# SBUF placement of the two transposed-probability buffers in a hand-synchronised attention and ternary-FFN kernel

A Trainium2 kernel in raw Bass for eight cores, reviewed for correctness before it was run.

## The reference

~~~python
import numpy as np
import jax
import jax.numpy as jnp
def _softmax(x, axis=-1):
    return jax.nn.softmax(x, axis=axis)
def _gelu(x):
    return jax.nn.gelu(x, approximate=True)
def _silu(x):
    return jax.nn.silu(x)
def _sigmoid(x):
    return jax.nn.sigmoid(x)
def _layernorm(x, axis=-1, eps=1e-5):
    m = jnp.mean(x, axis=axis, keepdims=True)
    v = jnp.var(x, axis=axis, keepdims=True)
    return (x - m) / jnp.sqrt(v + eps)
def _scatter_add(tgt, idx, src, axis=0):
    return tgt.at[idx].add(src)
def _segment_sum(src, seg, n):
    return jax.ops.segment_sum(src, seg, n)
kernel_name = 'mk_seq_preln_d1_jaxref_1024_600205'
def setup_inputs(seed: int = 0):
    np.random.seed(seed)
    _w = jnp.asarray
    def _L0_attn_setup():
        import jax, jax.numpy as jnp
        import numpy as np
        MAX_DISTANCE = 10
        BIAS_SCALE = 0.01
        def distance_bias(seq_len, dtype):
            pos = jnp.arange(seq_len, dtype=dtype)
            d = jnp.abs(pos[None, :] - pos[:, None])
            return jnp.clip(d, 0, MAX_DISTANCE) * BIAS_SCALE
        key = jax.random.key(seed)
        k1, k2 = jax.random.split(key)
        B, S, D_IN, D_OUT = (4, 2048, 1024, 1024)
        x = jax.random.normal(k1, (B, S, D_IN), dtype=jnp.float32)
        W = jax.random.normal(k2, (D_OUT, D_IN), dtype=jnp.float32) * (1.0 / np.sqrt(D_IN))
        b = jnp.zeros((D_OUT,), dtype=jnp.float32)
        return {'x': x, 'W': W, 'b': b}
    _L0_attn_in = _L0_attn_setup()
    def _L0_ffn_setup():
        import jax, jax.numpy as jnp
        import numpy as np
        EPS = 1e-05
        @jax.custom_vjp
        def ste_quantize(w):
            scale = jnp.maximum(jnp.mean(jnp.abs(w)), EPS)
            return jnp.clip(jnp.round(w / scale), -1.0, 1.0)
        def _ste_fwd(w):
            return (ste_quantize(w), None)
        def _ste_bwd(_, g):
            return (g,)
        ste_quantize.defvjp(_ste_fwd, _ste_bwd)
        key = jax.random.key(seed)
        k1, k2 = jax.random.split(key)
        x = jax.random.normal(k1, (8, 8192, 1024), dtype=jnp.float32)
        weight = jax.random.normal(k2, (1024, 1024), dtype=jnp.float32) * 0.02
        return {'x': x, 'weight': weight}
    _L0_ffn_in = _L0_ffn_setup()
    _d = {
        "L0_attn_x": _L0_attn_in["x"],
        "L0_attn_W": _L0_attn_in["W"],
        "L0_attn_b": _L0_attn_in["b"],
        "L0_ffn_weight": _L0_ffn_in["weight"],
    }
    _x0 = _d["L0_attn_x"]
    _d["L0_attn_x"] = jax.random.normal(jax.random.fold_in(jax.random.key(seed), 1), (8, 4096, 1024), dtype=_x0.dtype)
    del _x0
    return _d
def reference(L0_attn_x, L0_attn_W, L0_attn_b, L0_ffn_weight):
    def _L0_attn_ref(x, W, b):
        import jax, jax.numpy as jnp
        import numpy as np
        MAX_DISTANCE = 10
        BIAS_SCALE = 0.01
        def distance_bias(seq_len, dtype):
            pos = jnp.arange(seq_len, dtype=dtype)
            d = jnp.abs(pos[None, :] - pos[:, None])
            return jnp.clip(d, 0, MAX_DISTANCE) * BIAS_SCALE
        f = jnp.einsum('bsd,hd->bsh', x, W) + b
        e = jnp.einsum('bih,bjh->bij', f, f) + distance_bias(x.shape[1], f.dtype)[None]
        attn = jax.nn.softmax(e, axis=-1)
        a = jnp.einsum('bij,bjh->bih', attn, f)
        return a
    def _L0_ffn_ref(x, weight):
        import jax, jax.numpy as jnp
        import numpy as np
        EPS = 1e-05
        @jax.custom_vjp
        def ste_quantize(w):
            scale = jnp.maximum(jnp.mean(jnp.abs(w)), EPS)
            return jnp.clip(jnp.round(w / scale), -1.0, 1.0)
        def _ste_fwd(w):
            return (ste_quantize(w), None)
        def _ste_bwd(_, g):
            return (g,)
        ste_quantize.defvjp(_ste_fwd, _ste_bwd)
        w_ternary = ste_quantize(weight)
        scale = jnp.maximum(jnp.mean(jnp.abs(weight)), EPS)
        return jnp.einsum('bsi,oi->bso', x, w_ternary * scale)
    x = L0_attn_x
    x = x + _L0_attn_ref(_layernorm(x, axis=-1), L0_attn_W, L0_attn_b)
    x = x + _L0_ffn_ref(_layernorm(x, axis=-1), L0_ffn_weight)
    return x
~~~

## The kernel before

This version failed with a data race:

~~~text
RaceCondition: Single-core race (core 0)
WRITE(pTb_31_73) without proper synchronization with prior op READ(fT_1_43) which is PE instruction #2087, but this WRITE is only synchronized with PE instructions through #2073.
Prior Instruction I-2404 :  PE Matmult out=[dt.float32@pb3_set:[[512, 128], [1, 512]]] in=[dt.bfloat16@fT_1_43_set+22272:[[32768, 128], [1, 512]], dt.bfloat16@fT_1_43_set+24192:[[32768, 128], [1, 128]]] start_tensor_calc=False stop_tensor_calc=False tile_size=(128, 128) tile_position=(0, 0) 
Current Instruction I-9845 : ACT TensorCopy out=[dt.bfloat16@pTb_31_73_set+1024:[[4096, 128], [1, 1024]]] in=[dt.bfloat16@pt1_set:[[1024, 128], [1, 1024]]]  update:S[act]++1
~~~

~~~python
import contextlib
import numpy as np
import concourse.bass as bass
import concourse.mybir as mybir
from concourse.bass_utils import run_bass_kernel_spmd
F32 = mybir.dt.float32
BF16 = mybir.dt.bfloat16
AF = mybir.ActivationFunctionType
ALU = mybir.AluOpType
AXX = mybir.AxisListType.X
P = 128
D = 1024
NH = D // P
S = 4096
NST = S // P
NCH = S // 512
EPS = 1e-5
MAXD = 10
BSCALE = 0.01
BWID = P + MAXD - 1
EPITCH = S + P
KiB = 1024
ARENA = 16512
ARENA_END = 229344
class Queue:
    def __init__(self, name, sem, chained):
        self.name = name
        self.sem = sem
        self.chained = chained
        self.n = 0
        self.ops = []
    def op(self, fn, *waits):
        self.n += 1
        self.ops.append((fn, waits, (self.sem, self.n), 1, None))
        return (self.sem, self.n)
    def dma(self, slot, fn, *waits):
        slot.v += 16
        self.ops.append((fn, waits, (slot.sem, slot.v), 16, None))
        return (slot.sem, slot.v)
    def last(self):
        return (self.sem, self.n)
    def emit(self, eng):
        seen = {}
        done = 0
        def wait(tok):
            sem, v = tok
            if v <= 0 or seen.get(sem.name, 0) >= v:
                return
            seen[sem.name] = v
            eng.wait_ge(sem, v)
        for fn, waits, post, amt, _ in self.ops:
            for tok in waits:
                if tok is not None:
                    wait(tok)
            if self.chained and amt == 1 and done:
                wait((self.sem, done))
            inst = fn(eng, wait)
            inst.then_inc(post[0], amt)
            if amt == 1:
                done = post[1]
class Slot:
    def __init__(self, sem):
        self.sem = sem
        self.v = 0
def build_nc():
    nc = bass.Bass("TRN2", target_bir_lowering=False,
                   detect_race_conditions=False)
    x_d = nc.dram_tensor("x", [S, D], F32, kind="ExternalInput").ap()
    wt_d = nc.dram_tensor("wt", [D, D], F32, kind="ExternalInput").ap()
    b_d = nc.dram_tensor("b", [D], F32, kind="ExternalInput").ap()
    ft_d = nc.dram_tensor("ft", [D, D], F32, kind="ExternalInput").ap()
    out_d = nc.dram_tensor("out", [S, D], F32, kind="ExternalOutput").ap()
    es_d = nc.dram_tensor("escr", [S, EPITCH], F32, kind="Internal").ap()
    with contextlib.ExitStack() as ctx:
        bank = [ctx.enter_context(nc.psum_tensor(f"pb{i}", [P, 512], F32))
                for i in range(6)]
        tbank = [ctx.enter_context(nc.psum_tensor(f"pt{i}", [P, 1024], BF16))
                 for i in range(2)]
        nviews = [0]
        def at(off, cols, dt, tag):
            nviews[0] += 1
            h = nc.alloc_sbuf_tensor_at(f"{tag}_{nviews[0]}", [P, cols], dt,
                                        offset=ARENA + off)
            size = cols * (4 if dt == F32 else 2)
            assert ARENA + off + size <= ARENA_END, (tag, off, size)
            return h[:, :]
        R_FT = 0
        R_F = 64 * KiB
        R_WT = 128 * KiB
        R_CM = 144 * KiB
        R_LN = 160 * KiB
        R_ER = 176 * KiB
        R_XB = 184 * KiB
        R_PT0 = 196 * KiB
        R_MISC = 204 * KiB
        fT = at(R_FT, NH * S, BF16, "fT")
        f_sb = at(R_F, NST * D, BF16, "f")
        wst = [at(R_F + (16 + 2 * i) * 2 * KiB, NH * P, F32, f"wst{i}")
               for i in range(NH)]
        WT = at(R_WT, NH * D, BF16, "WT")
        cmax = at(R_CM, S, F32, "cmax")
        lnb = [at(R_LN + i * 2 * KiB, D, BF16, f"lnb{i}") for i in range(2)]
        ln1T = at(R_LN + 4 * KiB, NH * 512, BF16, "ln1T")
        NER = 4
        ering = [at(R_ER + i * 2 * KiB, 512, F32, f"er{i}")
                 for i in range(NER)]
        xb = [at(R_XB + i * 4 * KiB, D, F32, f"xb{i}") for i in range(3)]
        xb.append(at(R_LN + 12 * KiB, D, F32, "xb3"))
        p31 = at(R_F + 28 * 2 * KiB, S, BF16, "p31")
        wqT = at(R_WT, NH * D, BF16, "wqT")
        eB = [at(R_LN, S, F32, "eB0"), at(R_FT, S, F32, "eB1"),
              at(R_FT + 16 * KiB, S, F32, "eB2")]
        p_sb = at(R_FT + 32 * KiB, S, BF16, "p")
        pT = [at(R_PT0, S, BF16, "pTa"),
              at(R_FT + 40 * KiB, S, BF16, "pTb")]
        xres = [at(R_FT + (48 + 4 * i) * KiB, D, F32, f"xres{i}")
                for i in range(2)]
        outb = at(R_FT + 56 * KiB, D, F32, "outb")
        ln2 = at(R_FT + 60 * KiB, D, BF16, "ln2")
        ln2T = at(R_FT + 62 * KiB, D, BF16, "ln2T")
        out1 = [at(R_ER + i * 4 * KiB, D, F32, f"o1{i}") for i in range(2)]
        acc = at(R_XB, 16 * P, F32, "acc")
        mo = [R_MISC]
        def misc(cols, dt, tag):
            o = (mo[0] + 31) // 32 * 32
            mo[0] = o + cols * (4 if dt == F32 else 2)
            return at(o, cols, dt, tag)
        idb = misc(P, BF16, "idb")
        idf = misc(P, F32, "idf")
        band = misc(BWID, F32, "band")
        tmp = misc(P, F32, "tmp")
        rm = misc(NST * 9, F32, "rm")
        negm = misc(NST, F32, "negm")
        lrow = misc(NST, F32, "lrow")
        b_sb = misc(NH, F32, "bsb")
        st = misc(64, F32, "st")
        def col(c, n=1):
            return st[:, c:c + n]
        BST, MV, STD, RSTD = 0, 24, 28, 30
        EPSC, ZERO, ONE2 = 32, 33, 34
        SCALE, HTH, NHTH, TOT = 36, 37, 38, 39
        RL, ABS8, ROWB = 40, 44, 52
        def mksem(name):
            return ctx.enter_context(nc.semaphore(name))
        PE = Queue("tensor", mksem("pe"), False)
        DVE = Queue("vector", mksem("dve"), True)
        ACT = Queue("scalar", mksem("act"), True)
        POOL = Queue("gpsimd", mksem("pool"), True)
        SP = Queue("sync", mksem("sp"), False)
        sl_x = [Slot(mksem(f"dx{i}")) for i in range(4)]
        sl_w = [Slot(mksem(f"dw{i}")) for i in range(NH)]
        sl_b = Slot(mksem("db"))
        sl_e = [Slot(mksem(f"de{i}")) for i in range(NER)]
        sl_e31 = [Slot(mksem(f"df{i}")) for i in range(8)]
        sl_row = [Slot(mksem(f"dr{i}")) for i in range(3)]
        sl_col = [Slot(mksem(f"dc{i}")) for i in range(3)]
        sl_res = [Slot(mksem(f"ds{i}")) for i in range(2)]
        sl_o = Slot(mksem("do"))
        POOL.op(lambda e, w: e.iota(
            tmp[:, :], [[1, P]], channel_multiplier=0,
            allow_small_or_imprecise_dtypes=True))
        POOL.op(lambda e, w: e.iota(
            band[:, :], [[1, BWID]], channel_multiplier=0,
            allow_small_or_imprecise_dtypes=True))
        t_iota = POOL.op(lambda e, w: e.iota(
            col(ROWB), [[1, 1]], base=0, channel_multiplier=1,
            allow_small_or_imprecise_dtypes=True))
        t_b = POOL.dma(sl_b, lambda e, w: e.dma_start(
            b_sb[:, :], b_d.rearrange("(c p) -> p c", p=P),
            allow_slow_non_contiguous=True))
        t_cm0 = POOL.op(lambda e, w: e.memset(cmax[:, :], -3.0e38))
        DVE.op(lambda e, w: e.memset(col(EPSC), EPS))
        DVE.op(lambda e, w: e.memset(col(ZERO), 0.0))
        t_const = DVE.op(lambda e, w: e.memset(col(ONE2, 2), 1.0))
        t_idf = DVE.op(lambda e, w: e.tensor_scalar(
            idf[:, :], tmp[:, :], col(ROWB), None, ALU.is_equal), t_iota)
        t_idb = DVE.op(lambda e, w: e.tensor_copy(idb[:, :], idf[:, :]))
        def emit_band():
            DVE.op(lambda e, w: e.tensor_scalar(
                band[:, :], band[:, :], col(ROWB), -float(MAXD - 1),
                ALU.subtract, ALU.add))
            DVE.op(lambda e, w: e.tensor_scalar(
                fband2[:, :], band[:, :], -1.0, float(MAXD),
                ALU.mult, ALU.add))
            DVE.op(lambda e, w: e.tensor_scalar_add(
                band[:, :], band[:, :], float(MAXD)))
            DVE.op(lambda e, w: e.tensor_tensor(
                band[:, :], band[:, :], fband2[:, :], ALU.min))
            return DVE.op(lambda e, w: e.tensor_scalar(
                band[:, :], band[:, :], 0.0, -BSCALE, ALU.max, ALU.mult))
        fband2 = at(R_ER, BWID, F32, "band2")
        def t_warm(e, w, n=24):
            inst = None
            for _ in range(n):
                inst = e.matmul(bank[0][:, 0:P], idf[:, :], idf[:, :],
                                start=True, stop=True)
            return inst
        PE.op(t_warm, t_idf)
        tfree = [None, None]
        tcount = [0]
        def tpack(srcs, waits, evac_q, dst, dst3, evac_waits):
            i = tcount[0] % 2
            tcount[0] += 1
            tb = tbank[i]
            def pe(e, w):
                inst = None
                for k, s_ in enumerate(srcs):
                    inst = e.transpose(tb[:, k * P:(k + 1) * P], s_, idb[:, :])
                return inst
            tp = PE.op(pe, tfree[i], t_idb, *waits)
            src = tb[:, 0:len(srcs) * P]
            if dst3:
                src = src.rearrange("p (c x) -> p c x", c=len(srcs))
            if evac_q is DVE:
                ev = DVE.op(lambda e, w: e.tensor_copy(dst, src), tp,
                            *evac_waits)
            else:
                ev = ACT.op(lambda e, w: e.copy(dst, src), tp, *evac_waits)
            tfree[i] = ev
            return tp, ev
        x_tok = {}
        apply_tok = {}
        xtr_tok = {}
        ln1T_tok = {}
        rstd_tok = {}
        fproj_pe = {}
        def x_load(s):
            w = apply_tok.get(s - 4)
            x_tok[s] = SP.dma(sl_x[s % 4], lambda e, w_: e.dma_start(
                xb[s % 4][:, :], x_d[s * P:(s + 1) * P, :]), w)
        def ln_rstd(src, k, *waits):
            b0 = BST + 12 * k
            DVE.op(lambda e, w: e.bn_stats(col(b0, 6), src[:, 0:512]), *waits)
            DVE.op(lambda e, w: e.bn_stats(col(b0 + 6, 6), src[:, 512:1024]))
            t = DVE.op(lambda e, w: e.bn_aggr(col(MV + 2 * k, 2),
                                              col(b0, 12)))
            ACT.op(lambda e, w: e.activation(
                col(STD + k), col(MV + 2 * k + 1), AF.Ln, bias=col(EPSC),
                scale=1.0), t, t_const)
            return ACT.op(lambda e, w: e.activation(
                col(RSTD + k), col(STD + k), AF.Exp, bias=col(ZERO),
                scale=-0.5))
        def ln_stats(s):
            rstd_tok[s] = ln_rstd(xb[s % 4], s % 2, x_tok[s])
        def ln_apply(s):
            k = s % 2
            apply_tok[s] = DVE.op(lambda e, w: e.tensor_scalar(
                lnb[k][:, :], xb[s % 4][:, :], col(MV + 2 * k),
                col(RSTD + k), ALU.subtract, ALU.mult),
                rstd_tok[s], xtr_tok.get(s - 2))
            if s + 4 < NST:
                x_load(s + 4)
        def xtrans(s, q=None):
            k, pos = s % 2, s % 4
            dst = ln1T.rearrange("p (c x) -> p c x", c=NH)[
                :, :, pos * P:(pos + 1) * P]
            srcs = [lnb[k][:, j * P:(j + 1) * P] for j in range(NH)]
            xtr_tok[s], ln1T_tok[s] = tpack(
                srcs, [apply_tok[s]], q or ACT, dst, True,
                [fproj_pe.get(s // 4 - 1)])
        cast_tok = {}
        fT_tok = {}
        fbank_free = [None, None]
        def w_load(h):
            sl_w[h].tok = SP.dma(sl_w[h], lambda e, w: e.dma_start(
                wst[h].rearrange("p (c x) -> p c x", c=NH),
                wt_d[:, h * P:(h + 1) * P].rearrange("(c p) x -> p c x", p=P)))
        def w_cast(h):
            cast_tok[h] = POOL.op(lambda e, w: e.tensor_copy(
                WT[:, h * D:(h + 1) * D], wst[h][:, :]), sl_w[h].tok)
        def fproj(c, h):
            bk = bank[4 + h % 2]
            def pe(e, w):
                inst = None
                for dc in range(NH):
                    inst = e.matmul(
                        bk[:, :], WT[:, h * D + dc * P:h * D + (dc + 1) * P],
                        ln1T[:, dc * 512:(dc + 1) * 512],
                        start=(dc == 0), stop=(dc == NH - 1))
                return inst
            tp = PE.op(pe, fbank_free[h % 2], cast_tok[h],
                       *[ln1T_tok[4 * c + i] for i in range(4)])
            fproj_pe[c] = tp
            base = h * S + c * 512
            fT_tok[(c, h)] = fbank_free[h % 2] = ACT.op(
                lambda e, w: e.activation(
                    fT[:, base:base + 512], bk[:, :], AF.Identity,
                    bias=b_sb[:, h:h + 1], scale=1.0), tp, t_b)
        f_tok = {}
        def ftrans(s, *waits):
            srcs = [fT[:, h * S + s * P:h * S + (s + 1) * P]
                    for h in range(NH)]
            _, f_tok[s] = tpack(srcs, [fT_tok[(s // 4, NH - 1)]], ACT,
                                f_sb[:, s * D:(s + 1) * D], False,
                                list(waits))
        ecount = [0]
        ebank_free = [None] * 4
        er_count = [0]
        er_free = [(None, None)] * NER
        store_toks = {}
        nq_of = {}
        e_last_dve = {}
        e_last_pe = [None]
        def egroup(I, q):
            hi = I - 4 * q
            lo = max(0, hi - 3)
            n = (hi - lo + 1) * P
            c0 = lo * P
            i = ecount[0] % 4
            ecount[0] += 1
            bk = bank[i]
            def pe(e, w):
                inst = None
                for h in range(NH):
                    w(fT_tok[(I // 4, h)])
                    inst = e.matmul(
                        bk[:, 0:n], fT[:, h * S + I * P:h * S + (I + 1) * P],
                        fT[:, h * S + c0:h * S + c0 + n],
                        start=(h == 0), stop=(h == NH - 1))
                return inst
            tp = PE.op(pe, ebank_free[i])
            e_last_pe[0] = tp
            if I == NST - 1:
                dst = eB[0][:, c0:c0 + n]
                slot = sl_e31[q]
                free = (fproj_pe[NCH - 1], None)
            else:
                r = er_count[0] % NER
                er_count[0] += 1
                dst = ering[r][:, 0:n]
                slot = sl_e[r]
                free = er_free[r]
            ta = ACT.op(lambda e, w: e.copy(dst, bk[:, 0:n]), tp, *free)
            ebank_free[i] = ta
            ready = ta
            if q == 0:
                bw = min(n, BWID)
                ready = DVE.op(lambda e, w: e.tensor_tensor(
                    dst[:, n - bw:n], dst[:, n - bw:n],
                    band[:, BWID - bw:BWID], ALU.add), ta)
            tm = DVE.op(lambda e, w: e.reduce_max(
                rm[:, I * 9 + q:I * 9 + q + 1], dst, AXX), ta)
            m = n - P if q == 0 else n
            if m:
                tm = DVE.op(lambda e, w: e.tensor_tensor(
                    cmax[:, c0:c0 + m], cmax[:, c0:c0 + m], dst[:, 0:m],
                    ALU.max), t_cm0)
            ts = SP.dma(slot, lambda e, w: e.dma_start(
                es_d[I * P:(I + 1) * P, c0:c0 + n], dst), ready)
            store_toks.setdefault(I, []).append(ts)
            if I != NST - 1:
                er_free[r] = (ts, tm)
            nq_of[I] = q + 1
            e_last_dve[I] = tm
        def nq(I):
            return (I + 4) // 4
        MB, MC = bank[4], bank[5]
        negm_tok = {}
        mb_tok = {}
        mb_free = [None]
        mc_free = [None]
        def mfin_col(I, *waits):
            k = nq_of[I]
            if I < NST - 1:
                t = PE.op(lambda e, w: e.transpose(
                    MC[:, 0:P], cmax[:, I * P:(I + 1) * P], idf[:, :]),
                    mc_free[0], *waits)
                mc_free[0] = DVE.op(lambda e, w: e.reduce_max(
                    rm[:, I * 9 + k:I * 9 + k + 1], MC[:, 0:P], AXX), t)
                k += 1
            negm_tok[I] = DVE.op(lambda e, w: e.reduce_max(
                negm[:, I:I + 1], rm[:, I * 9:I * 9 + k], AXX, negate=True))
        tmp_free = [None]
        def mfin_row(I):
            if I == NST - 1:
                return
            t = DVE.op(lambda e, w: e.tensor_scalar(
                tmp[:, :], idf[:, :], 0.0, negm[:, I:I + 1], ALU.mult,
                ALU.add), tmp_free[0])
            mb_tok[I] = tmp_free[0] = PE.op(lambda e, w: e.transpose(
                MB[:, 0:P], tmp[:, :], idf[:, :]), t, mb_free[0])
        row_tok = {}
        col_tok = {}
        exp_tok = {}
        expc_tok = {}
        av_pe = {}
        ptr_pe = {}
        pT_tok = {}
        sub_tok = {}
        def eslot(I):
            return (NST - 1 - I) % 3
        def loadE(I):
            k = eslot(I)
            if I in (NST - 2, NST - 3):
                free = [e_last_pe[0]]
            elif I == NST - 4:
                free = [exp_tok[NST - 1]] + store_toks[NST - 1]
            else:
                free = [exp_tok[I + 3], expc_tok.get(I + 3)]
            n = (I + 1) * P
            stored = store_toks[I] if I >= NST - 4 else []
            row_tok[I] = SP.dma(sl_row[k], lambda e, w: e.dma_start(
                eB[k][:, 0:n], es_d[I * P:(I + 1) * P, 0:n]),
                *free, *stored)
            below = []
            for J in range(max(I + 1, NST - 4), NST):
                below += store_toks[J]
            if I >= NST - 5:
                for J in range(I + 1, NST):
                    below += store_toks[J]
            col_tok[I] = SP.dma(sl_col[k], lambda e, w: e.dma_start(
                eB[k][:, n:S].rearrange("p (j x) -> p j x", x=P),
                es_d[(I + 1) * P:S, I * P:(I + 1) * P].rearrange(
                    "(j p) x -> p j x", p=P)), *free, *below)
        def sub(I):
            n = NST - 1 - I
            k = eslot(I)
            v = eB[k][:, (I + 1) * P:S].rearrange("p (j x) -> p j x", x=P)
            mbv = MB[:, 0:P].unsqueeze(1).broadcast_to([P, n, P])
            sub_tok[I] = mb_free[0] = DVE.op(lambda e, w: e.tensor_tensor(
                v, v, mbv, ALU.add), col_tok[I], mb_tok[I])
        def prow(I):
            return p31 if I == NST - 1 else p_sb
        def exp_row(I):
            n = (I + 1) * P
            k = eslot(I)
            src = eB[k][:, 0:n]
            exp_tok[I] = ACT.op(lambda e, w: e.activation(
                prow(I)[:, 0:n], src, AF.Exp, bias=negm[:, I:I + 1],
                scale=1.0, accum_out=lrow[:, I:I + 1]),
                negm_tok[I], row_tok.get(I), ptr_pe.get(I + 1))
        def exp_col(I):
            if I == NST - 1:
                return
            n = (I + 1) * P
            k = eslot(I)
            expc_tok[I] = ACT.op(lambda e, w: e.activation(
                pT[I % 2][:, n:S], eB[k][:, n:S], AF.Exp, bias=col(ZERO),
                scale=1.0), sub_tok[I], av_pe.get(I + 2))
        def npack(I):
            return (I + 8) // 8
        def ptrans(I, g, q):
            j0 = 8 * g
            j1 = min(j0 + 8, I + 1)
            srcs = [prow(I)[:, j * P:(j + 1) * P] for j in range(j0, j1)]
            ptr_pe[I], pT_tok[(I, g)] = tpack(
                srcs, [exp_tok[I]], q, pT[I % 2][:, j0 * P:j1 * P], False,
                [av_pe.get(I + 2)])
        csum_tok = {}
        l_pe = {}
        rl_tok = {}
        acc_free = [None]
        def csum(I):
            n = NST - 1 - I
            if n == 0:
                return
            src = pT[I % 2][:, (I + 1) * P:S]
            h = n // 2
            t = None
            if n == 1:
                t = POOL.op(lambda e, w: e.tensor_copy(
                    acc[:, 0:P], src[:, 0:P]), expc_tok[I], acc_free[0])
                h = 1
            else:
                t = POOL.op(lambda e, w, h=h: e.tensor_tensor(
                    acc[:, 0:h * P], src[:, 0:h * P], src[:, h * P:2 * h * P],
                    ALU.add), expc_tok[I], acc_free[0])
                if n % 2:
                    t = POOL.op(lambda e, w: e.tensor_tensor(
                        acc[:, 0:P], acc[:, 0:P], src[:, (n - 1) * P:n * P],
                        ALU.add))
            cur = h
            while cur > 1:
                h = cur // 2
                t = POOL.op(lambda e, w, h=h, cur=cur: e.tensor_tensor(
                    acc[:, 0:h * P], acc[:, 0:h * P],
                    acc[:, (cur - h) * P:cur * P], ALU.add))
                cur -= h
            csum_tok[I] = t
        def lmm(I):
            if I == NST - 1:
                return
            l_pe[I] = acc_free[0] = PE.op(lambda e, w: e.matmul(
                MC[:, 256:258], acc[:, 0:P], col(ONE2, 2), start=True,
                stop=True), csum_tok[I], mc_free[0])
        def rl(I):
            k = RL + I % 2
            if I == NST - 1:
                rl_tok[I] = DVE.op(lambda e, w: e.reciprocal(
                    col(k), lrow[:, I:I + 1]), exp_tok[I])
                return
            mc_free[0] = DVE.op(lambda e, w: e.tensor_tensor(
                col(k), MC[:, 256:257], lrow[:, I:I + 1], ALU.add),
                l_pe[I], exp_tok[I])
            rl_tok[I] = DVE.op(lambda e, w: e.reciprocal(col(k), col(k)))
        out1_tok = {}
        res_tok = {}
        def res_load(I):
            free = [out1_tok.get((I + 2, 1)), e_last_pe[0]]
            res_tok[I] = SP.dma(sl_res[I % 2], lambda e, w: e.dma_start(
                xres[I % 2][:, :], x_d[I * P:(I + 1) * P, :]), *free)
        def av(I, nb, j0, j1):
            order = list(range(I + 1, NST)) + list(range(0, I + 1))
            def pe(e, w):
                inst = None
                for pos in range(j0, j1):
                    j = order[pos]
                    if j > I:
                        w(expc_tok[I])
                    else:
                        w(pT_tok[(I, j // 8)])
                    w(f_tok[j])
                    inst = e.matmul(
                        bank[nb][:, :], pT[I % 2][:, j * P:(j + 1) * P],
                        f_sb[:, j * D + nb * 512:j * D + (nb + 1) * 512],
                        start=(pos == 0), stop=(pos == NST - 1))
                return inst
            waits = []
            if j0 == 0:
                waits = [out1_tok.get((I + 1, nb)), ebank_free[nb]]
            av_pe[I] = PE.op(pe, *waits)
        def out1_half(I, nb):
            s0 = nb * 512
            out1_tok[(I, nb)] = DVE.op(lambda e, w: e.scalar_tensor_tensor(
                out1[I % 2][:, s0:s0 + 512], bank[nb][:, :],
                col(RL + I % 2), xres[I % 2][:, s0:s0 + 512],
                ALU.mult, ALU.add), av_pe[I], res_tok[I], rl_tok[I],
                *[t for r in er_free for t in r])
        ln2_rstd = {}
        ln2_tok = {}
        ln2T_pe = {}
        ln2T_tok = {}
        ffn_pe = {}
        fin_tok = {}
        o_tok = {}
        def ln2_stats(I):
            ln2_rstd[I] = ln_rstd(out1[I % 2], I % 2)
        def ln2_apply(I):
            k = I % 2
            ln2_tok[I] = DVE.op(lambda e, w: e.tensor_scalar(
                ln2[:, :], out1[k][:, :], col(MV + 2 * k), col(RSTD + k),
                ALU.subtract, ALU.mult), ln2_rstd[I], ln2T_pe.get(I + 1))
        def ln2_trans(I):
            srcs = [ln2[:, j * P:(j + 1) * P] for j in range(NH)]
            ln2T_pe[I], ln2T_tok[I] = tpack(
                srcs, [ln2_tok[I]], ACT, ln2T[:, :], False,
                [ffn_pe.get(I + 1)])
        wq_tok = [None]
        def ffn(I):
            for nb in range(2):
                bk = bank[2 + nb]
                def pe(e, w, nb=nb, bk=bk):
                    inst = None
                    for c in range(NH):
                        inst = e.matmul(
                            bk[:, :], ln2T[:, c * P:(c + 1) * P],
                            wqT[:, c * D + nb * 512:c * D + (nb + 1) * 512],
                            start=(c == 0), stop=(c == NH - 1))
                    return inst
                ffn_pe[I] = PE.op(pe, ln2T_tok[I], wq_tok[0],
                                  ebank_free[2 + nb], fin_tok.get((I + 1, nb)))
                ffn_pe[(I, nb)] = ffn_pe[I]
        def final(I):
            for nb in range(2):
                s0 = nb * 512
                fin_tok[(I, nb)] = DVE.op(
                    lambda e, w, s0=s0, nb=nb: e.scalar_tensor_tensor(
                        outb[:, s0:s0 + 512], bank[2 + nb][:, :], col(SCALE),
                        out1[I % 2][:, s0:s0 + 512], ALU.mult, ALU.add),
                    ffn_pe[(I, nb)], o_tok.get(I + 1))
            o_tok[I] = SP.dma(sl_o, lambda e, w: e.dma_start(
                out_d[I * P:(I + 1) * P, :], outb[:, :]), fin_tok[(I, 1)])
        def ft_load(i, c, free):
            return SP.dma(sl_x[i], lambda e, w: e.dma_start(
                xb[i][:, :], ft_d[c * P:(c + 1) * P, :]), free)
        ab_tok = {}
        ft_tok = {}
        def absum_load(c):
            free = ab_tok.get(c - 3) or apply_tok[NST - 4 + c % 3]
            ft_tok[c] = ft_load(c % 3, c, free)
        def absum(c):
            i = c % 3
            ab_tok[c] = ACT.op(lambda e, w: e.activation(
                xb[i][:, :], xb[i][:, :], AF.Abs, bias=col(ZERO), scale=1.0,
                accum_out=col(ABS8 + c)), ft_tok[c])
        def scale_prep():
            DVE.op(lambda e, w: e.reduce_sum(col(TOT), col(ABS8, 8), AXX),
                   ab_tok[7])
            t = DVE.op(lambda e, w: e.tensor_scalar(
                tmp[:, :], idf[:, :], 0.0, col(TOT), ALU.mult, ALU.add))
            tp = PE.op(lambda e, w: e.matmul(
                MB[:, 0:2], tmp[:, :], col(ONE2, 2), start=True, stop=True),
                t, fbank_free[0])
            tmp_free[0] = tp
            mb_free[0] = DVE.op(lambda e, w: e.tensor_scalar(
                col(SCALE), MB[:, 0:1], 1.0 / (D * D), EPS, ALU.mult,
                ALU.max), tp)
            DVE.op(lambda e, w: e.tensor_scalar_mul(
                col(HTH), col(SCALE), 0.5))
            return DVE.op(lambda e, w: e.tensor_scalar_mul(
                col(NHTH), col(SCALE), -0.5))
        q_tok = {}
        def quant_load(c):
            free = q_tok.get(c - 3) or ab_tok[7 if c == 1 else c + 6
                                              if c == 0 else 5]
            ft_tok[8 + c] = ft_load(c % 3, c, free)
        def quant(c, ready):
            i = c % 3
            dst = wqT[:, c * D:(c + 1) * D]
            POOL.op(lambda e, w: e.tensor_scalar(
                dst, xb[i][:, :], col(NHTH), None, ALU.is_lt),
                ft_tok[8 + c], ready, fproj_pe[NCH - 1])
            POOL.op(lambda e, w: e.tensor_scalar(
                xb[i][:, :], xb[i][:, :], col(HTH), None, ALU.is_gt))
            q_tok[c] = POOL.op(lambda e, w: e.tensor_tensor(
                dst, xb[i][:, :], dst, ALU.subtract))
            wq_tok[0] = q_tok[c]
        for s in range(4):
            x_load(s)
        for h in range(NH):
            w_load(h)
        for h in range(NH):
            w_cast(h)
        ln_stats(0)
        ln_stats(1)
        ln_apply(0)
        xtrans(0, DVE)
        ln_stats(2)
        ln_apply(1)
        xtrans(1, DVE)
        ln_stats(3)
        ln_apply(2)
        xtrans(2, DVE)
        ln_apply(3)
        xtrans(3, DVE)
        emit_band()
        for c in range(NCH):
            nxt = 4 * (c + 1)
            more = c + 1 < NCH
            for h in range(NH):
                fproj(c, h)
                if more:
                    if h == 1:
                        ln_stats(nxt)
                    if h == 3:
                        ln_stats(nxt + 1)
                    if h == 4:
                        ln_apply(nxt)
                    if h == 6:
                        ln_apply(nxt + 1)
                        ln_stats(nxt + 2)
                else:
                    absum_load(h)
                    if h >= 1:
                        absum(h - 1)
            if more:
                groups = [(I, q) for I in range(4 * c, 4 * c + 4)
                          for q in range(nq(I))]
                def x2():
                    ln_apply(nxt + 2)
                    ln_stats(nxt + 3)
                packs = [
                    lambda: xtrans(nxt),
                    lambda: (xtrans(nxt + 1), x2()),
                    lambda: ftrans(4 * c),
                    lambda: (xtrans(nxt + 2), ln_apply(nxt + 3)),
                    lambda: ftrans(4 * c + 1),
                    lambda: xtrans(nxt + 3),
                    lambda: ftrans(4 * c + 2),
                    lambda: ftrans(4 * c + 3),
                ]
                done = 0
                for i, (I, q) in enumerate(groups):
                    egroup(I, q)
                    want = (i + 1) * len(packs) // len(groups)
                    while done < want:
                        packs[done]()
                        done += 1
            else:
                absum(7)
                ready = scale_prep()
                todo = {}
                def when(i, fn):
                    todo.setdefault(i, []).append(fn)
                groups = [(I, q) for I in (31, 30, 29, 28)
                          for q in range(nq(I))]
                for k in range(8):
                    when(1 + 3 * k, lambda k=k: quant_load(k))
                    when(3 + 3 * k, lambda k=k: quant(k, ready))
                when(9, lambda: mfin_col(31))
                when(9, lambda: exp_row(31))
                for g in range(4):
                    when(15 + 2 * g, lambda g=g: ptrans(
                        31, g, ACT if g % 2 else DVE))
                for k in range(4):
                    when(23 + 2 * k, lambda k=k: ftrans(28 + k, ptr_pe[31]))
                when(19, lambda: mfin_col(30, e_last_dve[30]))
                when(21, lambda: mfin_row(30))
                for i, (I, q) in enumerate(groups):
                    egroup(I, q)
                    for fn in todo.pop(i, []):
                        fn()
                for i in sorted(todo):
                    for fn in todo[i]:
                        fn()
        loadE(30)
        res_load(31)
        loadE(29)
        rl(31)
        sub(30)
        last_cm = e_last_dve[28]
        for I in range(NST - 1, -1, -1):
            nx, nn, pv = I - 1, I - 2, I + 1
            first = I == NST - 1
            if nx >= 0:
                exp_row(nx)
            if not first:
                ln2_stats(pv)
            if nx >= 0:
                exp_col(nx)
                csum(nx)
            if nx >= 0:
                res_load(nx)
            if I - 3 >= 0:
                loadE(I - 3)
            if not first:
                ln2_apply(pv)
            marks = {}
            def at_mark(nb, pos, fn):
                marks.setdefault((nb, pos), []).append(fn)
            if I < NST - 1:
                at_mark(0, 4, lambda: lmm(I))
                at_mark(0, 4, lambda: rl(I))
            if nn >= 0:
                at_mark(0, 8, lambda: mfin_col(nn, last_cm))
                at_mark(0, 16, lambda: mfin_row(nn))
            if nx >= 0:
                places = [(0, 20), (0, 28), (1, 6), (1, 14)]
                if first:
                    places = [(1, 6), (1, 14), (1, 20), (1, 26)]
                for g in range(npack(nx)):
                    at_mark(*places[g], lambda g=g: ptrans(
                        nx, g, ACT if g % 2 else DVE))
            if not first:
                at_mark(1, 20, lambda: ln2_trans(pv))
            if nn >= 0:
                at_mark(1, 2, lambda: sub(nn))
            for nb in range(2):
                cut = sorted({0, 32} | {p for (n_, p) in marks if n_ == nb})
                for a, b in zip(cut, cut[1:]):
                    for fn in marks.get((nb, a), []):
                        fn()
                    av(I, nb, a, b)
                out1_half(I, nb)
            if not first:
                ffn(pv)
                final(pv)
        ln2_stats(0)
        ln2_apply(0)
        ln2_trans(0)
        ffn(0)
        final(0)
        with nc.Block() as block:
            @block.tensor
            def _(eng):
                PE.emit(eng)
            @block.vector
            def _(eng):
                DVE.emit(eng)
            @block.scalar
            def _(eng):
                ACT.emit(eng)
            @block.sync
            def _(eng):
                SP.emit(eng)
                eng.wait_ge(sl_o.sem, sl_o.v)
            @block.gpsimd
            def _(eng):
                POOL.emit(eng)
    return nc
_NC_CACHE = {}
def get_nc():
    if S not in _NC_CACHE:
        _NC_CACHE[S] = build_nc()
    return _NC_CACHE[S]
def kernel(L0_attn_x, L0_attn_W, L0_attn_b, L0_ffn_weight):
    x = np.ascontiguousarray(np.asarray(L0_attn_x))
    W = np.asarray(L0_attn_W)
    b = np.ascontiguousarray(np.asarray(L0_attn_b))
    wf = np.asarray(L0_ffn_weight)
    wt = np.ascontiguousarray(W.T)
    ft = np.ascontiguousarray(wf.T)
    B, S_, Dm = x.shape
    assert Dm == D and B == 8 and S_ == S
    nc = get_nc()
    in_maps = [{"x": x[c], "wt": wt, "b": b, "ft": ft} for c in range(B)]
    res = run_bass_kernel_spmd(nc, in_maps, core_ids=list(range(B)))
    return np.stack([np.asarray(r["out"]) for r in res.results], axis=0)
~~~

## The change

The kernel computes one batch element per core: layernorm, projection, symmetric attention scores spilled to DRAM, softmax, the attention product, then a second layernorm and a ternary-weight FFN. SBUF is one arena in which phase-two buffers reuse the space of `fT`, and hand-written queues carry all semaphores. The revision exchanges the addresses of the two `pT` buffers. Block 31, whose probabilities are transposed while the last score groups still read `fT`, now lands in the dedicated area at `R_PT0`, and the even buffer takes the place inside the old `fT`.

~~~diff
--- before.py
+++ after.py
@@ -110,10 +110,10 @@
         wqT = at(R_WT, NH * D, BF16, "wqT")
         eB = [at(R_LN, S, F32, "eB0"), at(R_FT, S, F32, "eB1"),
               at(R_FT + 16 * KiB, S, F32, "eB2")]
         p_sb = at(R_FT + 32 * KiB, S, BF16, "p")
-        pT = [at(R_PT0, S, BF16, "pTa"),
-              at(R_FT + 40 * KiB, S, BF16, "pTb")]
+        pT = [at(R_FT + 40 * KiB, S, BF16, "pTa"),
+              at(R_PT0, S, BF16, "pTb")]
         xres = [at(R_FT + (48 + 4 * i) * KiB, D, F32, f"xres{i}")
                 for i in range(2)]
         outb = at(R_FT + 56 * KiB, D, F32, "outb")
         ln2 = at(R_FT + 60 * KiB, D, BF16, "ln2")
~~~

## The check

The check is the build for the chip, then a run in the instruction-level simulator with its race detector on. The run must end, and the outputs must be finite and agree with the reference within bounds. The ways it can end:

A. it passes
B. a data race: two accesses to the same memory (SBUF, PSUM or DRAM) that nothing orders, a PSUM bank conflict among them
C. a semaphore race: a wait that different increments can meet, or an increment or clear that is not ordered with a wait and can change what the wait sees
D. deadlock or hang: instructions wait on each other for ever, whether the build finds the cycle, the simulator stops, or the run times out
E. NaN or inf turns up in an output or on the way
F. wrong values: finite, but they differ from the reference by more than the check allows
G. a read of memory that was never written or still holds another tile's data, or an access out of bounds
H. the build refuses the kernel: no space, an operand or instruction that the hardware rules do not allow, or a check of the builder such as low-precision accumulation
I. the chip stops the program with an error

## The review, before the run

**The changed lines.** Block 31 uses `pT[31 % 2]`, now at 196–204 KiB. `xb[2]` ends at 196 KiB and `R_MISC` starts at 204 KiB, so nothing else lives there. The reported conflict (an ACT copy of `ptrans(31, 1)` against a score matmul reading `fT`) is gone.

`pT[0]` now covers `fT` for h=5. Its first writers are `exp_col(30)` and the evacuations of `ptrans(30, g)`. ACT has already executed the copy of the last `egroup`, which waits on that group's `tp`, the final `e_last_pe`. The `ftrans(28 + k)` reads sit at marks 23 to 29 of 32 groups, so they precede that point on PE. Safe.

**Other reuse of `fT`.**
- `eB1`, `eB2` and `xres`: the first DMA into each waits on `e_last_pe[0]`. Safe.
- `p_sb`: `exp_row(30)` waits on `row_tok[30]` and follows the last score copy on ACT. Safe.
- `ln2`, `ln2T` and `outb` are written only after `av_pe` or a later PE token. Safe.

**Other buffers.**
- `p31` over `f_sb` rows 28–31: `ftrans(28 + k, ptr_pe[31])` is evaluated after `ptrans(31, 3)`. Safe.
- `eB0` reload: `loadE(28)` waits on `exp_tok[31]` and all of `store_toks[31]`. Safe.
- `out1` over `ering`: `out1_half` waits on every `er_free` token. Safe.
- `pT` reuse: `exp_col` and `ptrans` wait on `av_pe.get(I + 2)`. That token also covers the POOL read in `csum(I + 2)`, because `lmm` waits on `csum_tok` earlier in the PE queue. Safe.
- PSUM: `MC` alternates through `mc_free`, `MB` through `mb_free`, and the transpose banks through `tfree`. Safe.
- DMA counts: each slot's next transfer is issued only after the previous one was waited for. Safe.
- Band, symmetry and layout: the lower triangle plus a transposed column load gives the right `lhsT` form. Safe.

**Least trusted: `acc`.** There is one `acc` buffer. POOL writes it in `csum`, and PE reads it in `lmm` as `acc[:, 0:P]`. The guard for reuse is `acc_free[0]`, passed by value when `csum` is traced and set only inside `lmm`.

The main loop traces `csum(nx)` at the top of iteration I, while `lmm(I)` is traced later, at `at_mark(0, 4, ...)`. So `csum(I-1)` is recorded before `lmm(I)` exists and picks up the token of `lmm(I+1)`.

With numbers:
- Iteration 31 traces `csum(30)`, which writes `acc[:, 0:P]`. `lmm(31)` is never issued.
- Iteration 30 traces `csum(29)` first. `acc_free[0]` is still `None`, so its only cross-engine wait is `expc_tok[29]`. With n=2 and h=1 it writes `acc[:, 0:P]`.
- Only then is `lmm(30)` traced, reading the same `acc[:, 0:P]`. It waits on `csum_tok[30]`.

A transitive order has to be ruled out. `expc_tok[29]` carries `sub_tok[29]` and `av_pe[31]`. Earlier ACT work adds `ptr_pe[30]` and the DVE statistics that follow `out1_half(31, 1)`, which again reach only `av_pe[31]`. `lmm(30)` sits behind `av(30, 0, 0, 4)`, after all of these on PE. `rl(30)`, the DVE op that waits on `l_pe[30]`, is traced after those statistics. No path orders `lmm(30)` before `csum(29)`.

By timing, the matmul probably reads first, since ACT must finish `exp_row(29)` and the Ln/Exp pair. The values may therefore be right, but the detector's message compares synchronised instruction numbers, so lucky timing does not help. If POOL wrote first, `lmm(30)` would be the unordered reader. Every later trip has the same off-by-one.

**Deadlock before that point.** SP's order (`loadE(30)`, `res_load(31)`, `loadE(29)`, `res_load(30)`, `loadE(28)`) waits only on earlier work. PE, ACT and DVE in iteration 31 form no cycle.

Chances: A 4%, B 91%, C 1%, D 1%, E 0.5%, F 1%, G 0.5%, H 0.5%, I 0.5%.

Forecast: B.

## The result

The version read memory that it had not written, or went out of bounds.

~~~text
RuntimeError: Attempt to read data for sbuf tensor rm_44_86 (id: 49) accessed memory that's partially uninitialized
~~~

## The repair

A later version passed the same check. Against the failing version:

~~~diff
--- before.py
+++ after.py
@@ -360,14 +360,14 @@
         mb_free = [None]
         mc_free = [None]
         def mfin_col(I, *waits):
-            k = nq_of[I]
+            q = nq_of[I]
+            k = q + (1 if I < NST - 1 else 0)
             if I < NST - 1:
                 t = PE.op(lambda e, w: e.transpose(
                     MC[:, 0:P], cmax[:, I * P:(I + 1) * P], idf[:, :]),
                     mc_free[0], *waits)
                 mc_free[0] = DVE.op(lambda e, w: e.reduce_max(
-                    rm[:, I * 9 + k:I * 9 + k + 1], MC[:, 0:P], AXX), t)
-                k += 1
+                    rm[:, I * 9 + q:I * 9 + q + 1], MC[:, 0:P], AXX), t)
             negm_tok[I] = DVE.op(lambda e, w: e.reduce_max(
                 negm[:, I:I + 1], rm[:, I * 9:I * 9 + k], AXX, negate=True))
         tmp_free = [None]
@@ -718,7 +718,6 @@
                 ln2_stats(pv)
             if nx >= 0:
                 exp_col(nx)
-                csum(nx)
             if nx >= 0:
                 res_load(nx)
             if I - 3 >= 0:
@@ -731,6 +730,8 @@
             if I < NST - 1:
                 at_mark(0, 4, lambda: lmm(I))
                 at_mark(0, 4, lambda: rl(I))
+            if nx >= 0:
+                at_mark(0, 4, lambda: csum(nx))
             if nn >= 0:
                 at_mark(0, 8, lambda: mfin_col(nn, last_cm))
                 at_mark(0, 16, lambda: mfin_row(nn))
~~~

## Which parts matter

Each of these was run through the same check:

- only the part of the repair at lines 363 to 363 (from `k = nq_of[I]`) of the failing version: read memory that it had not written, or went out of bounds, as before
- only the part of the repair at lines 369 to 370 (from `rm[:, I * 9 + k:I * 9 + k + 1], MC[:, 0:P], AXX), t)`) of the failing version: failed with a data race ("RaceCondition: Single-core race (core 0) / WRITE(acc_39_81) without proper synchronization with prior op READ(acc_39_81) which is PE instruction #2337, but this WRITE is only synchronized with PE instructions through #2332. / Prior Instruction I-2680 :  PE Matmult out=[dt.float32@pb5_set+256:[[512, 128], [1, 2]]] in=[dt.float32@st_48_90_set+34:[[64, 128], [1, 2]], dt.float32@acc_39_81_set:[[2048, 128], [1, 128]]] start_tensor_calc=True stop_tensor_calc=True tile_size=(128, 128) tile_position=(0, 0)  update:S[pe]++1")
- only the part of the repair at lines 734 to 734 (from `if nn >= 0:`) of the failing version: read memory that it had not written, or went out of bounds, as before
- the repair without its part at lines 363 to 363 (from `k = nq_of[I]`) of the failing version: passed the check
- the repair without its part at lines 369 to 370 (from `rm[:, I * 9 + k:I * 9 + k + 1], MC[:, 0:P], AXX), t)`) of the failing version: read memory that it had not written, or went out of bounds, as before
- the repair without its part at lines 721 to 721 (from `csum(nx)`) of the failing version: failed with a data race ("RaceCondition: Single-core race (core 0) / WRITE(acc_39_81) without proper synchronization with prior op READ(acc_39_81) which is PE instruction #2337, but this WRITE is only synchronized with PE instructions through #2332. / Prior Instruction I-2680 :  PE Matmult out=[dt.float32@pb5_set+256:[[512, 128], [1, 2]]] in=[dt.float32@st_48_90_set+34:[[64, 128], [1, 2]], dt.float32@acc_39_81_set:[[2048, 128], [1, 128]]] start_tensor_calc=True stop_tensor_calc=True tile_size=(128, 128) tile_position=(0, 0)  update:S[pe]++1")

## Why

**The fault.** It sits in `mfin_col`, which the change did not touch. Queue functions are stored when the program is traced and called later, in `emit`, by `inst = fn(eng, wait)`. A Python lambda reads an enclosing variable at the time of the call. `mfin_col` stores a lambda that uses `k`, then runs `k += 1`:

- the deferred write is `rm[:, I * 9 + k:I * 9 + k + 1], MC[:, 0:P], AXX), t)`;
- the deferred read is `negm[:, I:I + 1], rm[:, I * 9:I * 9 + k], AXX, negate=True))`.

By emission both see the incremented `k`. The read needs that value; the write needed the old one.

**Arithmetic.** `mfin_col(31)` skips the branch, so `k` is 8. It reads columns 279 to 286, all written by `egroup(31, 0..7)`.

The next `mfin_col` call on the DVE queue is `mfin_col(30)`. `nq(30)` is 34 // 4 = 8, so `k` ends at 9. The column maximum goes to 30 * 9 + 9 = 279, which is row 31's column 0, already consumed. The read covers 270 to 278. `egroup` wrote 270 to 277, and nothing ever writes 278. That is a partially uninitialised read of `rm`, as the message says. The message prints no column; row 30 comes from counting.

**The lines that decide.** The part at 369 to 370 writes column `q` and drops `k += 1`. Alone it clears the `rm` error and exposes a race on `acc`. The repair without it fails as before.

**Line 363.** The part at 363 is not needed to pass. Without it, `q` inside `mfin_col` resolves to the `q` of `build_nc`, left at 7 by the last group loop. The column maximum is then written to column 7, and only columns 0 to nq − 1 are read. For rows 28 to 30 it overwrites one group's row maximum; for lower rows it is not read at all. All bytes read are written, and the run passed.

A softmax shift need not be the true maximum provided row and column parts share it and the exponentials neither overflow nor all underflow. `mfin_row` broadcasts the same `negm`, and column 0, whose group holds the diagonal, is still read. That this explains the pass is reasoning; no run isolates it. So 369 to 370 without 363 stops the read of unwritten memory but leaves the column maximum in the wrong place. The two together cure it. Binding the old value, `lambda e, w, k=k:` on that reduce, should do the same (not run).

**The second fault.** Moving `csum(nx)` from line 721 to mark `(0, 4)`, behind `lmm(I)`, concerns `acc`. With 721 left in, the race on `acc` is reported. The move makes `acc_free[0]` hold the token of `lmm(I)` when `csum(nx)` is traced. Adding the mark alone leaves the `rm` error. Both faults were in this version, and `rm` is read first.

**Not settled.** The move without its 734 half was not run. The exchange of the `pT` addresses plays no part in the `rm` error; the faulty lines were the same in the earlier version, whose run reported the race on `pTb` instead.

## On a chip

By the code it could do harm: `negm` would take its maximum over an SBUF word that the kernel never wrote and omit the column maximum, so a large value there would shift the exponents far down and spoil the row, while a small one could pass unnoticed. This rests on the code alone; no chip run is shown.

## The review in hindsight

The review passed over `mfin_col` with "PSUM: `MC` alternates through `mc_free`, `MB` through `mb_free`, and the transpose banks through `tfree`. Safe." That settles when `MC` is read, not where the result goes. `rm` is never mentioned, and its columns were not counted against the reads.

The code shows the fault before any run: `k += 1` follows a stored lambda that uses `k`, and `emit` calls it later. Some stored functions bind the values that change between trips as defaults, as in `h=h, cur=cur` in `csum` and `nb=nb, bk=bk` in `ffn`. This lambda binds nothing.

The race on `acc` that the review named is real. The run with only 369 to 370 reports it, as a `WRITE(acc_39_81)` against a matmul's read, and the repair moves `csum` for it. It is the next failure, not the first. The review examined earlier work for buffer reuse and ordering and, under "Deadlock before that point", for deadlock, but not for unwritten reads. 91% for B therefore rested on a correct finding and a partly checked assumption that nothing fails sooner.

## What to carry to other kernels

Where a kernel records lambdas and emits them later, look for any captured variable that is reassigned after the lambda is stored, and work out addresses with its final value. For each small table of partial results, list the columns written and the columns read for the first and last rows. When a real fault is found, still check earlier steps for other kinds of failure, since a run may stop at an earlier one, as it did here. A passing run does not prove a softmax maximum: the repair without its part at 363 passed, though by the code its column maximum landed in the wrong place.
